# A change to a kernel

A Trainium2 kernel in raw Bass. Each change is traced through the code before it is run; then its result is given, and at the end why.

## The inputs

From the reference program:

~~~python
kernel_name = 'mk_conv_preact_d2_conv_nchw256_r4_45886f'
~~~

The reference program's inputs, by name, type and shape:

~~~text
x: float32 [8, 64, 16, 16]
L0_conv_W_qkv: float32 [256, 64]
L0_conv_b_qkv: float32 [256]
L0_conv_W1: float32 [32, 64]
L0_conv_b1: float32 [32]
L0_conv_W2: float32 [64, 32]
L0_conv_b2: float32 [64]
L0_conv_Wp: float32 [64, 64]
L0_conv_bp: float32 [64]
L1_conv_w_om: float32 [108, 64, 3, 3]
L1_conv_b_om: float32 [108]
L1_conv_w_dcn: float32 [64, 64, 3, 3]
~~~

## The kernel

This version passes the check below. Parts that the changes do not touch are left out, as marked.

~~~python
import concourse.bass as bass
from concourse import mybir
from contextlib import ExitStack
B, C, H, W = 8, 64, 16, 16
HW = H * W
HALVES = 2
J = B // HALVES
P = HALVES * C
N = J * HW
ALL = B * HW
TAPS = 9
PH, PW = H + 2, W + 2
HEADS, HD = 8, 8
SCALE = float(HD) ** -0.5
EPS = 1e-5
GC = 2
DG = 4
CG = C // DG
PAIRS = (TAPS + 1) // 2
OM = 3 * DG * TAPS
ND = DG * TAPS
STACK = 3 * ND
STRIP = 4
STRIPS = H // STRIP
WROWS = P // W
REACH = 2
SHIFTS = 5
FIRST_ROW = -(1 + REACH) - WROWS * (SHIFTS // 2)
SROWS = (STRIPS - 1) * STRIP + 2 + WROWS
TROWS = WROWS * (SHIFTS - 1) + SROWS
BANK = 512
OUTS = ALL // BANK
HF = HW // 2
CHUNKS = 3
TC = TAPS // CHUNKS
CONV = [0, 1, 2, 3]
TAPSTEPS = 6
CENTER = SHIFTS // 2
POOL_TAPS = 3
STEPS = 9
T = B * STEPS
RING = 12
HX = 6
LEAD = 4
BLOCKS = 5 * 3
WGROUPS = J * BLOCKS // 4
BY_POOL = (1, 3, 5, 7)
YW = [2 * HW, 2 * HW, HW]
MSLOT = 3 * BANK + 3 * HW
MASKS = {0: {4: 0, 8: 1}, 1: {0: 2, 2: 3, 4: 4, 8: 5}}
CHUNK, VALS = 6, 3
SEL_Y = {1: 0, 3: 1, 7: 2}
FINAL = 5
def bank_of(b):
    blk, kj = divmod(b, 3)
    ki, dp = divmod(blk, 2)
    return ki, dp, kj, 3 * ki + kj
def relu_count(t, pool):
    return sum((k % STEPS in BY_POOL) == pool for k in range(t + 1))
def seventh(i, m):
    at = i * STEPS + m - 1
    while at >= 0:
        i, m = divmod(at, STEPS)
        if m in SEL_Y and i + 1 < B:
            return "y", 3 * (i + 1) + SEL_Y[m] + 1
        if m == FINAL and i:
            return "f", i
        if m in MASKS[i % 2] and i // 2 + 1 < len(CONV):
            return "m", CHUNK * (i // 2 + 1) + MASKS[i % 2][m] + 1
        at -= 1
    return "y", 3
def bass_local_attention_then_deformable_conv(nc, x, cf, wom, sel16, rows16, out):
    fp32, bf16, fp16 = mybir.dt.float32, mybir.dt.bfloat16, mybir.dt.float16
    i32, u16 = mybir.dt.int32, mybir.dt.uint16
    ALU = mybir.AluOpType
    ACT = mybir.ActivationFunctionType
    AX = mybir.AxisListType
    KEPT = [("gnp", P), ("gnd", P), ("ident", P), ("wfin", PAIRS * C), ("fold", C), ("bias", 8), ("table", SHIFTS)]
    ATTENTION = [("wqkv", 4 * P), ("w1", P), ("w2", P), ("wp", P), ("headsum", 2 * 32)]
    with ExitStack() as ctx:
        def sb(name, shape, dt=fp32):
            return ctx.enter_context(nc.sbuf_tensor(name, shape, dt))
        def sem(name):
            return ctx.enter_context(nc.semaphore(name))
        def views(words, *names):
            out_, at = {}, 0
            for key, n in names:
                out_[key] = words[:, at:at + n]
                at += n
            assert at <= words.shape[1], (at, words.shape)
            return out_
        kept = sb("kept", [P, sum(n for _, n in KEPT)])
        cst = views(kept, *KEPT)
        gnp, gnd, ident, bias, table = (cst[k] for k in ("gnp", "gnd", "ident", "bias", "table"))
        bcast = sb("bcast", [P, (2 * DG + 2 * J) * P], fp16)
        minus_by = sb("minus_by", [P, 2 * DG * P], fp16)
        selx2 = sb("selx2", [STACK + 2, 2 * TAPS * P], bf16)
        sely = sb("s_sely", [STACK + 2, PAIRS * P], bf16)
        selm = sb("s_selm", [STACK + 2, 3 * P + 3 * C], bf16)
        wa = sb("wa", [P, 3 * C])
        wb = sb("wb", [P, 6 * C])
# ... lines 102 to 110 left out
        PAD = J * PH * PW
# ... lines 112 to 126 left out
        ATT = [("pooled", N), ("q", N), ("chans", N), ("hidden", N), ("img", PAD), ("kpad", PAD), ("hsum", J * PH * W),
# ... lines 128 to 132 left out
        xs, masks = v["xs"], v["masks"]
        hx = sb("hx_selx", [P, HX * BANK])
        selx = hx[0:STACK + 2, 0:TAPS * P // 2].bitcast(bf16)
        haty2 = sb("haty", [P, 2 * PAIRS * HW], fp16)
        haty = [haty2[:, k * PAIRS * HW:(k + 1) * PAIRS * HW] for k in range(2)]
        phi, plo = haty2[:, 0:TAPS * HF], haty2[:, TAPS * HF:2 * TAPS * HF]
        disty = sb("disty", [P, 2 * BANK])
        tall = sb("tall", [P, J * TROWS * W])
# ... lines 141 to 144 left out
        ybias = sb("ybias", [P, 1])
        x2seq = sb("x2seq", [C, ALL])
        ps = ctx.enter_context(nc.psum_tensor("ps", [P, 8 * BANK], fp32))
        def bank(i, n=1):
            return ps[:, i * BANK:(i + n) * BANK]
        def images(t, w=HW):
            return t[:, :].rearrange("p (j n) -> p j n", j=J)
        def padded(t):
            return t[:, :].rearrange("p (j r c) -> p j r c", j=J, r=PH)
        def shifted(t, tap):
            return padded(t)[:, :, tap // 3:tap // 3 + H, tap % 3:tap % 3 + W]
        def halfimages(ap, c):
            return grid(ap)[:, 2 * c:2 * c + 2]
        def grid(ap):
            return ap.rearrange("p (j r c) -> p j r c", j=J, r=H)
        def block_diagonal(n):
            return xs[:, n * P:(n + 1) * P]
        def transposed(g, d):
            return bank(g % 4)[0:C].rearrange("p (g d c) -> p g d c", d=2, c=CG)[:, :, d]
        def window_groups(g, d):
            rows = xs[d * C:(d + 1) * C, g * BANK:(g + 1) * BANK]
            return rows.rearrange("p (g d c) -> p g d c", d=2, c=CG)[:, :, d]
        def by_matrix(t, a, dp):
            return t[:, (2 * a + dp) * 2 * P:(2 * a + dp + 1) * 2 * P]
        def mask_columns(t, tap):
            return t[:, tap // 2 * P:(tap // 2 + 1) * P].rearrange("p (d e c) -> p e d c", d=DG, e=2)[:, tap % 2]
        def mask_slice(c, k):
            at = c % 2 * MSLOT
            if k < 3:
                return masks[:, at + k * BANK:at + (k + 1) * BANK]
            return masks[:, at + 3 * BANK + (k - 3) * HW:at + 3 * BANK + (k - 2) * HW]
        def mask_of(i, part):
            c, side_ = divmod(i, 2)
            at = c % 2 * MSLOT
            if part < 2:
                m = masks[:, at:at + 3 * BANK].rearrange("p (k i n) -> p k i n", k=3, i=2)[:, :, side_, part * HF:(part + 1) * HF]
            else:
                m = masks[:, at + 3 * BANK:at + MSLOT].rearrange("p (k i n) -> p k i n", k=3, i=2)[:, :, side_]
            return m.rearrange("p k (s n) -> p s k n", s=2)
        s_x = [sem("s_x0"), sem("s_x1")]
        s_cst, s_wom, s_sel, s_rows = sem("s_cst"), sem("s_wom"), sem("s_sel"), sem("s_rows")
        s_zero = sem("s_zero")
        s_bn = sem("s_bn")
        s_kept, s_bcast, s_byd, s_selxd = sem("s_kept"), sem("s_bcast"), sem("s_byd"), sem("s_selxd")
        s_perm, s_wtap, s_wzero, s_wfin = sem("s_perm"), sem("s_wtap"), sem("s_wzero"), sem("s_wfin")
        s_stats, s_pair, s_eps, s_rstd = sem("s_stats"), sem("s_pair"), sem("s_eps"), sem("s_rstd")
        s_pool, s_qkv, s_ev, s_chans = sem("s_pool"), sem("s_qkv"), sem("s_ev"), sem("s_chans")
# ... lines 192 to 200 left out
        s_stack = {k: [sem(f"s_{k}stack{n}") for n in range(len(CONV))] for k in "xym"}
        s_amaxed = sem("s_amaxed")
        s_amax, s_amaxT, s_choice = sem("s_amax"), sem("s_amaxT"), sem("s_choice")
        s_spread, s_minus, s_xszero = sem("s_spread"), sem("s_minus"), sem("s_xszero")
        s_staged, s_ybias = sem("s_staged"), sem("s_ybias")
        s_tr, s_xsa, s_xsd = sem("s_tr"), sem("s_xsa"), sem("s_xsd")
        s_mb, s_mask = sem("s_mb"), sem("s_mask")
        s_sely, s_absy, s_hiy, s_uy, s_loy = (sem(n) for n in ("s_sely", "s_absy", "s_hiy", "s_uy", "s_loy"))
# ... lines 209 to 213 left out
        PER = {s_selx: T, s_absx: T, s_hxa: relu_count(T - 1, False), s_hxp: relu_count(T - 1, True), s_by: T, s_mult: T,
# ... lines 215 to 217 left out
        def reach(eng, signal, n, it):
            if not isinstance(it, int):
                eng.wait_ge(signal, it * PER[signal] + n)
            elif n > 0:
                eng.wait_ge(signal, n)
        def settled(eng, it):
            if not isinstance(it, int):
                eng.sem_inc(s_settled, 1)
        QKV = [(0, 0), (1, 0), (0, 1), (1, 1), (3, 0), (3, 1), (2, 0), (2, 1)]
        QK = 4
        BORDER = [2, 0, 3, 1] + list(range(4, TAPS))
        PB = [4, 6, 0]
        block = ctx.enter_context(nc.Block())
        @block.sync
        def _(sp):
            for c in range(2):
                sp.dma_start(xin[:, c * BANK:(c + 1) * BANK], x[:, c * BANK:(c + 1) * BANK]).then_inc(s_x[c], 16)
            sp.dma_start(bcast[:, 2 * DG * P:], sel16["bcast"][:, 3 * DG * P:]).then_inc(s_bcast, 16)
            sp.dma_start(womt[:, :], wom).then_inc(s_wom, 16)
            sp.dma_start(selx.bitcast(u16), sel16["selx"]).then_inc(s_selxd, 16)
            by = sel16["bcast"][:, DG * P:3 * DG * P].rearrange("p (g d a q x) -> p g a q d x", g=2, d=2, a=2, q=2)
            for a in range(2):
                for dp in range(2):
                    for half in range(2):
                        dst = by_matrix(bcast, a, dp)[:, half * P:(half + 1) * P].rearrange("p (d x) -> p d x", d=2)
                        sp.dma_start(dst, by[:, dp, a, half]).then_inc(s_byd, 16)
            sp.dma_start(sely[:, :].bitcast(u16), sel16["sely"]).then_inc(s_sel, 16)
            for k in range(3):
                for a in range(2):
                    sp.dma_start(selm[:, k * P + a * C:k * P + (a + 1) * C].bitcast(u16).rearrange("p (d c) -> p d c", d=DG),
                                 mask_columns(sel16["selm"], 3 * a + k)).then_inc(s_sel, 16)
                sp.dma_start(selm[:, 3 * P + k * C:3 * P + (k + 1) * C].bitcast(u16).rearrange("p (d c) -> p d c", d=DG),
                             mask_columns(sel16["selm"], 6 + k)).then_inc(s_sel, 16)
            for k in "xym":
                sp.dma_start(stack[k][STACK:STACK + 2, :].bitcast(u16), rows16["x" if k == "x" else "y"]).then_inc(s_rows, 16)
            sp.wait_ge(s_x2, 2)
            for h in range(HALVES):
                sp.dma_start(x2seq[:, :].rearrange("c (j h n) -> c j h n", j=J, h=HALVES)[:, :, h, :],
                             images(x2)[h * C:(h + 1) * C]).then_inc(s_x2seq, 16)
            for n in CONV:
                sp.wait_ge(s_parts, n + 1)
                for k in "xym":
                    row = "myx".index(k)
                    for i in range(3):
                        sp.dma_start(stack[k][i * ND:(i + 1) * ND, n * BANK:(n + 1) * BANK],
                                     parts[row * ND:(row + 1) * ND, n % 2, i]).then_inc(s_stack[k][n], 16)
            for n, c in enumerate([OUTS - 1] + list(range(OUTS - 1))):
                sp.wait_ge(s_y, n + 1)
                sp.dma_start(out[:, c * BANK:(c + 1) * BANK], x2seq[:, c * BANK:(c + 1) * BANK]).then_inc(s_out, 16)
            sp.wait_ge(s_out, 16 * OUTS)
        @block.gpsimd
        def _(pool):
            nc.gpsimd.memset(img[:, :], 0.0).then_inc(s_zero, 1)
            nc.gpsimd.memset(hsum[:, :], 0.0).then_inc(s_zero, 1)
            nc.gpsimd.memset(minushalf[:, :], -0.5).then_inc(s_zero, 1)
            nc.gpsimd.memset(kpad[:, :], 0.0).then_inc(s_zero, 1)
            nc.gpsimd.memset(vpad[:, :], 0.0).then_inc(s_zero, 1)
            nc.gpsimd.memset(wb[:, :], 0.0).then_inc(s_wzero, 1)
            nc.gpsimd.memset(dup[0], 0.0).then_inc(s_zero, 1)
            nc.gpsimd.memset(dup[1], 0.0).then_inc(s_zero, 1)
            pool.wait_ge(s_zero, 7)
            pool.wait_ge(s_eps, 1)
            nc.gpsimd.tensor_tensor(rstd[:, :], vareps[:, :], minushalf[:, :], ALU.pow).then_inc(s_rstd, 1)
            pool.wait_ge(s_pool, 2)
            nc.gpsimd.memset(tall[:, :], 0.0).then_inc(s_zero, 1)
            for c in range(2):
                pool.wait_ge(s_ev, 2 + 2 * c)
                for t in range(TAPS - POOL_TAPS, TAPS):
                    nc.gpsimd.tensor_tensor(halfimages(prod[:, t * N:(t + 1) * N], c), halfimages(q[:, :], c),
                                            shifted(kpad, t)[:, 2 * c:2 * c + 2], ALU.mult).then_inc(s_prodpool, 1)
            pool.wait_ge(s_byd, 16 * 8)
            nc.gpsimd.tensor_scalar(minus_by[:, :], bcast[:, 0:2 * DG * P], -1.0, None, ALU.mult).then_inc(s_minus, 1)
            pool.wait_ge(s_log, 2 * TAPS)
            pool.wait_ge(s_down, 2)
            nc.gpsimd.memset(xs[:, :], 0.0).then_inc(s_xszero, 1)
            pool.wait_ge(s_ev, 8)
            for t in range(2):
                pool.wait_ge(s_pbcopy, t + 1)
                nc.gpsimd.tensor_tensor(grid(prod[:, t * N:(t + 1) * N]), grid(prod[:, t * N:(t + 1) * N]),
                                        shifted(vpad, t), ALU.mult).then_inc(s_pvpool, 1)
            pool.wait_ge(s_pvpool, 2)
            nc.gpsimd.tensor_tensor(prod[:, 0:N], prod[:, 0:N], prod[:, N:2 * N], ALU.add).then_inc(s_pvpool, 1)
            pool.wait_ge(s_pv, 6)
            nc.gpsimd.tensor_tensor(prod[:, 6 * N:7 * N], prod[:, 6 * N:7 * N], prod[:, 7 * N:8 * N],
                                    ALU.add).then_inc(s_pvpool, 1)
            pool.wait_ge(s_selxd, 16)
            for dp in range(2):
                for d2 in range(2):
                    at = (2 * dp + d2) * W
                    src = selx.rearrange("p (t c) -> p t c", t=TAPS)[:, :, at:at + W]
                    dst = selx2[:, dp * TAPS * P:(dp + 1) * TAPS * P].rearrange(
                        "p (t d r x) -> p t d r x", t=TAPS, d=2, r=4)[:, :, d2]
                    nc.gpsimd.tensor_copy(dst, src.unsqueeze(2).to_broadcast([STACK + 2, TAPS, 4, W])).then_inc(s_spread, 1)
            pool.wait_ge(s_eps, 2)
            nc.gpsimd.tensor_tensor(rstd[:, :], vareps[:, :], minushalf[:, :], ALU.pow).then_inc(s_rstd, 1)
            def low_y(i, e, hats, it):
                k, w = 3 * i + e, YW[e]
                reach(pool, s_hxp, hats, it)
                d = disty[C:P, k % 2 * BANK:k % 2 * BANK + w]
                hi = haty[i % 2][C:P, e * BANK:e * BANK + w]
                reach(pool, s_hiy, k + 1, it)
                settled(pool, it)
                nc.gpsimd.tensor_scalar(d, d, 1.0, 0.0, ALU.min, ALU.max).then_inc(s_uy, 1)
                reach(pool, s_uy, 2 * k + 1, it)
                settled(pool, it)
                nc.gpsimd.tensor_scalar(d, d, -1.0, 1.0, ALU.add, ALU.mult).then_inc(s_uy, 1)
                reach(pool, s_uy, 2 * k + 2, it)
                nc.gpsimd.tensor_tensor(hi, d, hi, ALU.add).then_inc(s_loy, 1)
            def minus_hat_x(t, lows, it):
                reach(pool, s_loy, lows, it)
                h = hx[:, t % HX * BANK:(t % HX + 1) * BANK]
                reach(pool, s_absx, t + 1, it)
                settled(pool, it)
                nc.gpsimd.tensor_scalar(h, h, 1.0, 0.0, ALU.min, ALU.max).then_inc(s_nearx, 1)
                reach(pool, s_nearx, relu_count(t, True), it)
                settled(pool, it)
                nc.gpsimd.tensor_scalar(h, h, -1.0, 1.0, ALU.add, ALU.mult).then_inc(s_hxp, 1)
            def sampling(it):
                for e in range(3):
# ... lines 337 to 359 left out
        def _(act):
# ... lines 361 to 381 left out
            def out_of_qkv(n):
                t, c = QKV[n]
                dst = {0: halfimages(q[:, :], c), 1: shifted(kpad, 4)[:, 2 * c:2 * c + 2],
                       2: shifted(vpad, 4)[:, 2 * c:2 * c + 2], 3: halfimages(chans[:, :], c)}[t]
                act.wait_ge(s_qkv, n + 1)
                nc.scalar.activation(dst, bank(2 * t + c).rearrange("p (j r c) -> p j r c", j=2, r=H), ACT.Identity,
                                     bias=bias[:, t:t + 1], scale=1.0 / TAPS).then_inc(s_ev, 1)
# ... lines 389 to 418 left out
            def offsets(n):
                act.wait_ge(s_conv, n + 1)
                if n >= 2:
                    act.wait_ge(s_amaxed, n - 1)
                o = om[:, n % 2 * BANK:(n % 2 + 1) * BANK]
                nc.scalar.activation(o, bank(4 + n % 2 * 2)[0:OM], ACT.Identity, bias=bias[0:OM, 7:8]).then_inc(s_omraw, 1)
                act.wait_ge(s_omraw, n + 1)
                nc.scalar.activation(o[0:ND], o[0:ND], ACT.Tanh, scale=0.5).then_inc(s_om, 1)
            def window_out(g, it):
                reach(act, s_tr, g + 1, it)
                for d in range(2):
                    ins = nc.scalar.copy(window_groups(g, d), transposed(g, d))
                ins.then_inc(s_xsa, 1)
            def mask_out(c, k, src, it):
                reach(act, s_mb, CHUNK * c + k + 1, it)
                if c >= 2:
                    reach(act, s_vals, VALS * 2 * (c - 1), it)
                nc.scalar.copy(mask_slice(c, k), src[:, 0:BANK if k < 3 else HW]).then_inc(s_mask, 1)
            def distance_y(i, e, it):
                k, w = 3 * i + e, YW[e]
                reach(act, s_sely, k + 1, it)
                reach(act, s_loy, k - 1, it)
                d = disty[:, k % 2 * BANK:k % 2 * BANK + w]
                nc.scalar.activation(d, bank(7)[:, 0:w], ACT.Abs, bias=ybias[:, :]).then_inc(s_absy, 1)
                reach(act, s_absy, k + 1, it)
                reach(act, s_by, STEPS * (i - 1), it)
                nc.scalar.activation(haty[i % 2][:, e * BANK:e * BANK + w], d, ACT.Relu, bias=1.0,
                                     scale=-1.0).then_inc(s_hiy, 1)
            def distance_x(t, it):
                h = hx[:, t % HX * BANK:(t % HX + 1) * BANK]
                reach(act, s_selx, t + 1, it)
                reach(act, s_mult, t - HX + 1, it)
                nc.scalar.activation(h, bank(5), ACT.Abs).then_inc(s_absx, 1)
                if t % STEPS not in BY_POOL:
                    reach(act, s_absx, t + 1, it)
                    nc.scalar.activation(h, h, ACT.Relu, bias=1.0, scale=-1.0).then_inc(s_hxa, 1)
            def sampling(it):
                for t in range(T):
                    i, m = divmod(t, STEPS)
                    if t + LEAD < T:
                        distance_x(t + LEAD, it)
                    if m in SEL_Y and i + 1 < B:
                        distance_y(i + 1, SEL_Y[m], it)
                    if m in MASKS[i % 2] and i // 2 + 1 < len(CONV):
                        mask_out(i // 2 + 1, MASKS[i % 2][m], bank(7), it)
            offsets(0)
            act.wait_ge(s_xszero, 1)
            for g in range(0, 8, 2):
                window_out(g, 0)
            offsets(1)
            for g in range(8, WGROUPS, 2):
                window_out(g, 0)
            offsets(2)
            act.wait_ge(s_ybias, 1)
            act.wait_ge(s_spread, 4)
            distance_y(0, 0, 0)
            distance_x(0, 0)
            distance_y(0, 1, 0)
# ... lines 477 to 486 left out
            with act.If(passes > 1):
                with act.Fori(1, passes) as it:
                    act.wait_ge(s_acc, it * B)
                    for g in range(0, WGROUPS, 2):
                        window_out(g, it)
                    for k in range(CHUNK):
                        mask_out(0, k, bank(k % 4), it)
                    act.wait_ge(s_ybias, it + 1)
                    for e in range(3):
                        distance_y(0, e, it)
                    for t in range(LEAD):
# ... lines 498 to 500 left out
        def _(dve):
            chain = [0]
            def link(ins):
                chain[0] += 1
                ins.then_inc(s_dve, 1)
                dve.wait_ge(s_dve, chain[0])
            def norm_stats(src, j):
                for i in (j, j + 1):
                    nc.vector.bn_stats(halfstat[:, 6 * i:6 * i + 6], src[:, i * HW:(i + 1) * HW]).then_inc(s_bn, 1)
                n = bn[0] = bn[0] + 2
                dve.wait_ge(s_bn, n)
                for i in (j, j + 1):
                    nc.vector.bn_aggr(meanvar[:, 2 * i:2 * i + 2], halfstat[:, 6 * i:6 * i + 6]).then_inc(s_stats, 1)
            def norm(src, n):
                dve.wait_ge(s_pair, n)
                link(nc.vector.tensor_copy(pair[:, :], bank(7)[:, 0:4 * J]))
                gap = pair[:, 2 * J:4 * J].rearrange("p (j s) -> p j s", s=2)[:, :, 0]
                var = pair[:, 0:2 * J].rearrange("p (j s) -> p j s", s=2)[:, :, 1]
                link(nc.vector.tensor_tensor(gap2[:, :], gap, gap, ALU.mult))
                nc.vector.scalar_tensor_tensor(vareps[:, :], gap2[:, :], EPS, var, ALU.add, ALU.add).then_inc(s_eps, 1)
                dve.wait_ge(s_rstd, n)
            def normalise(dst, src, j, rows=slice(0, P)):
                return nc.vector.tensor_scalar(dst, grid(src[:, :])[rows, j], pair[rows, 2 * j:2 * j + 1],
                                               rstd[rows, j:j + 1], ALU.subtract, ALU.mult)
# ... lines 525 to 533 left out
            for c in range(2):
# ... lines 535 to 540 left out
                link(nc.vector.tensor_tensor(po, hs[:, :, 0:H, :], hs[:, :, 1:H + 1, :], ALU.add))
                nc.vector.tensor_tensor(po, po, hs[:, :, 2:H + 2, :], ALU.add).then_inc(s_pool, 1)
            dve.wait_ge(s_kept, 16)
            nc.vector.tensor_scalar(b2half[:, :], bias[:, 5:6], 0.5, None, ALU.mult).then_inc(s_chans, 1)
            for c in range(2):
                dve.wait_ge(s_ev, 2 + 2 * c)
                for t in range(TAPS - POOL_TAPS):
                    nc.vector.tensor_tensor(halfimages(prod[:, t * N:(t + 1) * N], c), halfimages(q[:, :], c),
                                            shifted(kpad, t)[:, 2 * c:2 * c + 2], ALU.mult).then_inc(s_prod, 1)
            dve.wait_ge(s_log, 2 * TAPS)
            logits = ps[:, 0:TAPS * HF].rearrange("p (t n) -> p t n", t=TAPS)
# ... lines 552 to 560 left out
            for k in range(CHUNKS):
                taps = slice(k * TC, (k + 1) * TC)
                nc.vector.tensor_tensor(d3[:, taps], d3[:, taps], den[:, :].unsqueeze(1).to_broadcast([P, TC, HF]),
                                        ALU.mult).then_inc(s_prob, 1)
            for k in range(CHUNKS):
                dve.wait_ge(s_hi, k + 1)
# ... lines 567 to 570 left out
            def pv_sum(a, b, n):
                dve.wait_ge(s_pv, n)
                nc.vector.tensor_tensor(prod[:, a * N:(a + 1) * N], prod[:, a * N:(a + 1) * N],
                                        prod[:, b * N:(b + 1) * N], ALU.add).then_inc(s_pvsum, 1)
# ... lines 575 to 608 left out
            def offset_parts(n):
                dve.wait_ge(s_om, n + 1)
                if n >= 2:
                    for k in "xym":
                        dve.wait_ge(s_stack[k][n - 2], 16 * 3)
                o = om[:, n % 2 * BANK:(n % 2 + 1) * BANK]
                part = [parts[:, n % 2, i] for i in range(3)]
                link(nc.vector.tensor_copy(part[0], o))
                link(nc.vector.tensor_tensor(rest, o, part[0], ALU.subtract))
                link(nc.vector.tensor_copy(part[1], rest))
                nc.vector.tensor_tensor(part[2], rest, part[1], ALU.subtract).then_inc(s_parts, 1)
                nc.vector.tensor_reduce(amax[:, n:n + 1], o, AX.X, ALU.max,
                                        apply_absolute_value=True).then_inc(s_amaxed, 1)
            def window_out(g, it):
                reach(dve, s_tr, g + 1, it)
                for d in range(2):
                    ins = nc.vector.tensor_copy(window_groups(g, d), transposed(g, d))
                ins.then_inc(s_xsd, 1)
# ... lines 627 to 643 left out
            def values(i, part, it):
                reach(dve, s_chunk, CHUNK * i + 2 * part + 2, it)
                if part == 0:
                    reach(dve, s_mask, CHUNK * (i // 2) + 3, it)
                    reach(dve, s_fin, i, it)
                if part == 2:
                    reach(dve, s_mask, CHUNK * (i // 2) + 6, it)
                w = 6 * C
                sums = bank(6 if part == 1 else 4)[:, 0:w].rearrange("p (s k n) -> p s k n", s=2, k=3)
                dst = vals[:, part * w:(part + 1) * w].rearrange("p (s k n) -> p s k n", s=2, k=3)
                nc.vector.tensor_tensor(dst, sums, mask_of(i, part), ALU.mult).then_inc(s_vals, 1)
            def accumulate(i, it):
                reach(dve, s_fin, i + 1, it)
                a = acc[:, i * HW:(i + 1) * HW]
                if isinstance(it, int):
                    nc.vector.tensor_copy(a, bank(7)[:, 0:HW]).then_inc(s_acc, 1)
                else:
                    nc.vector.tensor_tensor(a, bank(7)[:, 0:HW], a, ALU.add).then_inc(s_acc, 1)
            def farthest():
                dve.wait_ge(s_amaxT, 1)
                link(nc.vector.tensor_reduce(far[0:1, 0:1], bank(6)[0:1, 0:OM], AX.X, ALU.max))
                link(nc.vector.tensor_scalar(far[0:1, 1:2], far[0:1, 0:1], float(REACH), float(SHIFTS - 1), ALU.is_gt,
                                             ALU.mult))
                nc.vector.tensor_scalar(choice[0:1, 0:1], far[0:1, 1:2], 1.0, None, ALU.add).then_inc(s_choice, 1)
            def sampling(it):
                for t in range(T):
# ... lines 670 to 681 left out
                values(B - 1, 1, it)
                values(B - 1, 2, it)
                accumulate(B - 1, it)
            nc.vector.tensor_copy(ybias[:, :], table[:, 0:1]).then_inc(s_ybias, 1)
            dve.wait_ge(s_xszero, 1)
            offset_parts(0)
            for g in range(1, 8, 2):
# ... lines 689 to 694 left out
            dve.wait_ge(s_amaxed, len(CONV))
            nc.vector.tensor_reduce(amax[:, len(CONV):], amax[:, 0:len(CONV)], AX.X, ALU.max).then_inc(s_amax, 1)
            sampling(0)
            dve.wait_ge(s_choice, 1)
            passes = dve.value_load(choice[0:1, 0:1], min_val=1, max_val=SHIFTS)
            with dve.If(passes > 1):
                with dve.Fori(1, passes) as it:
                    dve.wait_ge(s_acc, it * B)
                    nc.vector.tensor_copy(ybias[:, :], table[:, bass.ds(nc.s_assert_within(it, 0, SHIFTS - 1), 1)]
                                          ).then_inc(s_ybias, 1)
                    for g in range(1, WGROUPS, 2):
                        window_out(g, it)
# ... lines 707 to 709 left out
            def sums(c, rows):
                return acc[rows, :].rearrange("p (h j n) -> p j h n", h=HALVES, j=J)[:, c]
# ... lines 712 to 719 left out
        def _(pe):
            def pair_stats(n):
                pe.wait_ge(s_stats, n * J)
                nc.tensor.matmul(bank(7)[:, 0:2 * J], gnp, meanvar[:, :], start=True, stop=True)
                nc.tensor.matmul(bank(7)[:, 2 * J:4 * J], gnd, meanvar[:, :], start=True, stop=True).then_inc(s_pair, 1)
            def dense(dst, w, src, c, signal):
                nc.tensor.matmul(bank(dst + c), w, src[:, c * BANK:(c + 1) * BANK], start=True, stop=True).then_inc(signal, 1)
            def keep_warm(products):
                for _ in range(products):
                    nc.tensor.matmul(bank(3), ident, kept[:, 0:BANK], start=True, stop=True)
# ... lines 730 to 737 left out
            def qkv(t, c):
                pe.wait_ge(s_pool, c + 1)
                dense(2 * t, cst["wqkv"][:, t * P:(t + 1) * P], pooled, c, s_qkv)
# ... lines 741 to 743 left out
            def logits(t, c, n):
                if t < TAPS - POOL_TAPS:
                    pe.wait_ge(s_prod, n)
                else:
                    pe.wait_ge(s_prodpool, n)
                for part in range(2):
                    for j in (2 * c, 2 * c + 1):
                        ins = nc.tensor.matmul(ps[32 * j:32 * j + 32, t * HF:(t + 1) * HF],
                                               cst["headsum"][:, 32 * part:32 * part + 32],
                                               prod[:, t * N + j * HW + part * HF:][:, 0:HF], start=(part == 0),
                                               stop=(part == 1), skip_group_check=True)
                ins.then_inc(s_log, 1)
# ... lines 756 to 771 left out
            pe.wait_ge(s_gate, 2)
            pe.wait_ge(s_bcast, 16)
            def pv_total(t, signal, count):
                pe.wait_ge(signal, count)
                for c in range(2):
                    ins = nc.tensor.matmul(bank(2 + c), ident, prod[:, t * N + c * BANK:][:, 0:BANK],
                                           start=(t == 2), stop=(t == 6))
                    if t == 6:
                        ins.then_inc(s_att, 1)
            for pos, t in enumerate(BORDER):
# ... lines 782 to 786 left out
                    else:
                        pe.wait_ge(s_pv, before - 1)
                for i in range(2 * J):
                    c = (2 * DG + i) * P
                    for prob in (phi, plo):
                        ins = nc.tensor.matmul(ps[:, PB[pos % 3] * BANK + i * HF:][:, 0:HF], bcast[:, c:c + P],
                                               prob[:, t * HF:(t + 1) * HF], start=(prob is phi), stop=(prob is plo))
# ... lines 794 to 804 left out
            def convolve(n, k):
                h, j = n // 2, n % 2 * 2
                ky, single = divmod(k, 2)
                if k == 0:
                    if h == 0:
                        pe.wait_ge(s_dup0, n + 1)
                    else:
                        pe.wait_ge(s_dup1, 2)
                    if n >= 2:
                        pe.wait_ge(s_omraw, n - 1)
                ins = nc.tensor.matmul(bank(4 + n % 2 * 2)[0:OM], womt[:, k * OM:(k + 1) * OM],
                                       shifted(dup[h], 3 * ky + 2 * single)[:, j:j + 2], start=(k == 0),
                                       stop=(k == TAPSTEPS - 1))
                if k == TAPSTEPS - 1:
                    ins.then_inc(s_conv, 1)
            def windows(g, src, first_row, it):
                if g >= 4:
                    if g % 2 == 0:
                        reach(pe, s_xsa, (g - 4) // 2 + 1, it)
                    else:
                        reach(pe, s_xsd, (g - 5) // 2 + 1, it)
                settled(pe, it)
                for k in range(4):
                    j, w = divmod(4 * g + k, BLOCKS)
                    row = first_row + w // 3 * STRIP + w % 3
                    ins = nc.tensor.transpose(bank(g % 4)[0:C, k * P:(k + 1) * P],
                                              images(src)[:, j, row * W:(row + STRIP) * W], ident)
                ins.then_inc(s_tr, 1)
            def spread_mask(c, k, dst, it):
                if isinstance(it, int) and k == 0:
                    pe.wait_ge(s_stack["m"][c], 16 * 3)
                src = stack["m"][:, c * BANK:(c + 1) * BANK]
                if k < 3:
                    nc.tensor.matmul(dst, selm[:, k * P:(k + 1) * P], src, start=True, stop=True).then_inc(s_mb, 1)
                    return
                w = selm[:, 3 * P + (k - 3) * C:3 * P + (k - 2) * C]
                for half in range(2):
                    ins = nc.tensor.matmul(dst[half * C:(half + 1) * C, 0:HW], w,
                                           src.rearrange("p (i h n) -> p h i n", i=2, h=2)[:, half], start=True, stop=True)
                ins.then_inc(s_mb, 1)
            def select_y(i, e, it):
                if isinstance(it, int) and e == 0 and i % 2 == 0:
                    pe.wait_ge(s_stack["y"][i // 2], 16 * 3)
                for k in range(YW[e] // HW):
                    p = 2 * e + k
                    ins = nc.tensor.matmul(bank(7)[:, k * HW:(k + 1) * HW], sely[:, p * P:(p + 1) * P],
                                           stack["y"][:, i * HW:(i + 1) * HW], start=True, stop=True)
                ins.then_inc(s_sely, 1)
            def select_x(t, it):
                i, m = divmod(t, STEPS)
                if isinstance(it, int) and t % (2 * STEPS) == 0:
                    pe.wait_ge(s_stack["x"][i // 2], 16 * 3)
                reach(pe, s_absx, t, it)
                for k in range(2):
                    ki, dp, kj, tap = bank_of(2 * m + k)
                    at = (dp * TAPS + tap) * P
                    ins = nc.tensor.matmul(bank(5)[:, k * HW:(k + 1) * HW], selx2[:, at:at + P],
                                           stack["x"][:, i * HW:(i + 1) * HW], start=True, stop=True)
                ins.then_inc(s_selx, 1)
            def spread_y(t, it):
                i, m = divmod(t, STEPS)
                reach(pe, s_mult, t - 1, it)
                if m in (0, 3, 7):
                    reach(pe, s_loy, 3 * i + (0, 3, 7).index(m) + 1, it)
                for k in range(2):
                    ki, dp, kj, tap = bank_of(2 * m + k)
                    p, a = divmod(tap, 2)
                    rows = by_matrix(minus_by if m in BY_POOL else bcast, a, dp)
                    for half in range(2):
                        at = (t % 2 * 2 + k) * BANK + half * HW
                        ins = nc.tensor.matmul(ps[:, at:at + HW], rows[:, half * P:(half + 1) * P],
                                               haty[i % 2][:, p * HW:(p + 1) * HW], start=True, stop=True)
                ins.then_inc(s_by, 1)
            def sampled(i, b, half, s):
                at = (2 * STEPS * i + b) % (2 * RING) * BANK
                return smp[:, at:at + 3 * BANK].rearrange("p (k q s n) -> p q s k n", k=3, q=2, s=STRIPS)[:, half, s]
            def window_of(i, row, ki, dp):
                h, j = divmod(i, J)
                n = j * BLOCKS + row * 3 + ki
                return block_diagonal(n)[:, h * C + dp * 32:h * C + dp * 32 + 32]
# ... lines 885 to 918 left out
                def upper(h, kj, start):
                    return nc.tensor.matmul(out_[h].rearrange("p (s n) -> p s n", s=STRIPS), wa[:, kj * C:(kj + 1) * C],
                                            both[:, kj], start=start, stop=False, skip_group_check=True)
                def below(h, kj, top, stop=False):
                    at = (2 * kj + top) * C
                    return nc.tensor.matmul(out_[h][:, top * HF:(top + 1) * HF].rearrange("p (s n) -> p s n", s=2),
                                            wb[:, at:at + C], lower[:, kj], start=False, stop=stop, skip_group_check=True)
# ... lines 926 to 934 left out
            def bank7_free(i, m, it):
                kind, n = seventh(i, m)
                reach(pe, {"y": s_absy, "f": s_acc, "m": s_mask}[kind], n, it)
# ... lines 938 to 981 left out
                windows(8 + k, tall, WROWS * CENTER, 0)
            windows(WGROUPS - 1, tall, WROWS * CENTER, 0)
            pe.wait_ge(s_rows, 16 * 3)
            pe.wait_ge(s_sel, 16 * 10)
            pe.wait_ge(s_byd, 16 * 8)
            pe.wait_ge(s_spread, 4)
            pe.wait_ge(s_minus, 1)
            select_y(0, 0, 0)
            select_x(0, 0)
            convolve(3, 0)
            pe.wait_ge(s_absy, 1)
            select_y(0, 1, 0)
            select_x(1, 0)
            convolve(3, 1)
            pe.wait_ge(s_absy, 2)
            select_y(0, 2, 0)
            select_x(2, 0)
# ... lines 999 to 1041 left out
def _layout(a):
    import numpy as np
    def diag(w):
        o = np.zeros((HALVES * w.shape[0], HALVES * w.shape[1]), np.float32)
        for h in range(HALVES):
            o[h * w.shape[0]:(h + 1) * w.shape[0], h * w.shape[1]:(h + 1) * w.shape[1]] = w
        return np.pad(o, ((0, P - o.shape[0]), (0, P - o.shape[1])))
    def rows(v):
        v = np.concatenate([v] * HALVES)
        return np.pad(v, (0, P - v.shape[0]))
# ... lines 1052 to 1071 left out
    bias = np.stack([rows(bq[:, t]) for t in range(4)] + [
        rows(a["L0_conv_b1"]), rows(a["L0_conv_b2"]), rows(a["L0_conv_bp"]),
        np.pad(a["L1_conv_b_om"][order], (0, P - OM))], axis=1)
    table = np.tile([-float(WROWS) * (s - CENTER) for s in (2, 0, 1, 3, 4)], (P, 1))
# ... lines 1076 to 1078 left out
    sely, selx, selm = (np.zeros((STACK + 2, n, P), np.float32) for n in (PAIRS, TAPS, PAIRS))
# ... lines 1080 to 1099 left out
    bx, by = np.zeros((P, DG, P)), np.zeros((P, DG, 2, P))
# ... lines 1101 to 1108 left out
    def bf16_bits(v):
        return (v.astype(np.float32).view(np.uint32) >> 16).astype(np.uint16)
# ... lines 1111 to 1119 left out
def kernel(**inputs):
# ... lines 1121 to 1125 left out
    d = {k: nc.dram_tensor("in_" + k, v.shape, mybir.dt.from_np(v.dtype), kind="ExternalInput").ap() for k, v in arrays.items()}
    out = nc.dram_tensor("out", (C, ALL), mybir.dt.float32, kind="ExternalOutput").ap()
# ... lines 1128 to 1134 left out
~~~

## The check

Each version is built for the chip and then run in the instruction-level simulator with its race detector on. The run must end, and the outputs must be finite and agree with the reference within bounds. A version can fail by a data race, a semaphore race, a deadlock, NaN or inf, wrong values, a read of memory that it has not written, or a refusal by the build. The simulator fills memory that was never written with NaN and refuses most reads of bytes that still belong to an earlier tile.

## Change 1, to the kernel above

~~~diff
--- before.py
+++ after.py
@@ -44,7 +44,8 @@
 LEAD = 4
 BLOCKS = 5 * 3
 WGROUPS = J * BLOCKS // 4
-BY_POOL = (1, 3, 5, 7)
+BY_POOL = (1, 2, 5, 7, 8)
+YTILES = 5
 YW = [2 * HW, 2 * HW, HW]
 MSLOT = 3 * BANK + 3 * HW
 MASKS = {0: {4: 0, 8: 1}, 1: {0: 2, 2: 3, 4: 4, 8: 5}}
@@ -92,10 +93,12 @@
         kept = sb("kept", [P, sum(n for _, n in KEPT)])
         cst = views(kept, *KEPT)
         gnp, gnd, ident, bias, table = (cst[k] for k in ("gnp", "gnd", "ident", "bias", "table"))
-        bcast = sb("bcast", [P, (2 * DG + 2 * J) * P], fp16)
-        minus_by = sb("minus_by", [P, 2 * DG * P], fp16)
+        bcast = sb("bcast", [P, 2 * J * P], fp16)
+        same_row = sb("same_row", [P, CG])
+        by_row = {s: sb(f"by_row{s}", [P, 2 * P], fp16) for s in "+-"}
+        low_row = sb("low_row", [P, 1])
         selx2 = sb("selx2", [STACK + 2, 2 * TAPS * P], bf16)
-        sely = sb("s_sely", [STACK + 2, PAIRS * P], bf16)
+        sely2 = sb("sely2", [STACK + 2, YTILES * P], bf16)
         selm = sb("s_selm", [STACK + 2, 3 * P + 3 * C], bf16)
         wa = sb("wa", [P, 3 * C])
         wb = sb("wb", [P, 6 * C])
@@ -133,8 +136,9 @@
         xs, masks = v["xs"], v["masks"]
         hx = sb("hx_selx", [P, HX * BANK])
         selx = hx[0:STACK + 2, 0:TAPS * P // 2].bitcast(bf16)
-        haty2 = sb("haty", [P, 2 * PAIRS * HW], fp16)
-        haty = [haty2[:, k * PAIRS * HW:(k + 1) * PAIRS * HW] for k in range(2)]
+        sely = hx[0:STACK + 2, TAPS * P // 2:(TAPS + PAIRS) * P // 2].bitcast(bf16)
+        haty2 = sb("haty", [P, 2 * YTILES * HW], fp16)
+        haty = [haty2[:, k * YTILES * HW:(k + 1) * YTILES * HW] for k in range(2)]
         phi, plo = haty2[:, 0:TAPS * HF], haty2[:, TAPS * HF:2 * TAPS * HF]
         disty = sb("disty", [P, 2 * BANK])
         tall = sb("tall", [P, J * TROWS * W])
@@ -164,8 +168,6 @@
         def window_groups(g, d):
             rows = xs[d * C:(d + 1) * C, g * BANK:(g + 1) * BANK]
             return rows.rearrange("p (g d c) -> p g d c", d=2, c=CG)[:, :, d]
-        def by_matrix(t, a, dp):
-            return t[:, (2 * a + dp) * 2 * P:(2 * a + dp + 1) * 2 * P]
         def mask_columns(t, tap):
             return t[:, tap // 2 * P:(tap // 2 + 1) * P].rearrange("p (d e c) -> p e d c", d=DG, e=2)[:, tap % 2]
         def mask_slice(c, k):
@@ -185,7 +187,7 @@
         s_cst, s_wom, s_sel, s_rows = sem("s_cst"), sem("s_wom"), sem("s_sel"), sem("s_rows")
         s_zero = sem("s_zero")
         s_bn = sem("s_bn")
-        s_kept, s_bcast, s_byd, s_selxd = sem("s_kept"), sem("s_bcast"), sem("s_byd"), sem("s_selxd")
+        s_kept, s_bcast, s_byrow, s_selxd = sem("s_kept"), sem("s_bcast"), sem("s_byrow"), sem("s_selxd")
         s_perm, s_wtap, s_wzero, s_wfin = sem("s_perm"), sem("s_wtap"), sem("s_wzero"), sem("s_wfin")
         s_stats, s_pair, s_eps, s_rstd = sem("s_stats"), sem("s_pair"), sem("s_eps"), sem("s_rstd")
         s_pool, s_qkv, s_ev, s_chans = sem("s_pool"), sem("s_qkv"), sem("s_ev"), sem("s_chans")
@@ -201,7 +203,7 @@
         s_stack = {k: [sem(f"s_{k}stack{n}") for n in range(len(CONV))] for k in "xym"}
         s_amaxed = sem("s_amaxed")
         s_amax, s_amaxT, s_choice = sem("s_amax"), sem("s_amaxT"), sem("s_choice")
-        s_spread, s_minus, s_xszero = sem("s_spread"), sem("s_minus"), sem("s_xszero")
+        s_spread, s_xszero = sem("s_spread"), sem("s_xszero")
         s_staged, s_ybias = sem("s_staged"), sem("s_ybias")
         s_tr, s_xsa, s_xsd = sem("s_tr"), sem("s_xsa"), sem("s_xsd")
         s_mb, s_mask = sem("s_mb"), sem("s_mask")
@@ -232,16 +234,10 @@
         def _(sp):
             for c in range(2):
                 sp.dma_start(xin[:, c * BANK:(c + 1) * BANK], x[:, c * BANK:(c + 1) * BANK]).then_inc(s_x[c], 16)
-            sp.dma_start(bcast[:, 2 * DG * P:], sel16["bcast"][:, 3 * DG * P:]).then_inc(s_bcast, 16)
+            sp.dma_start(bcast[:, :], sel16["bcast"][:, 3 * DG * P:]).then_inc(s_bcast, 16)
             sp.dma_start(womt[:, :], wom).then_inc(s_wom, 16)
             sp.dma_start(selx.bitcast(u16), sel16["selx"]).then_inc(s_selxd, 16)
-            by = sel16["bcast"][:, DG * P:3 * DG * P].rearrange("p (g d a q x) -> p g a q d x", g=2, d=2, a=2, q=2)
-            for a in range(2):
-                for dp in range(2):
-                    for half in range(2):
-                        dst = by_matrix(bcast, a, dp)[:, half * P:(half + 1) * P].rearrange("p (d x) -> p d x", d=2)
-                        sp.dma_start(dst, by[:, dp, a, half]).then_inc(s_byd, 16)
-            sp.dma_start(sely[:, :].bitcast(u16), sel16["sely"]).then_inc(s_sel, 16)
+            sp.dma_start(sely.bitcast(u16), sel16["sely"]).then_inc(s_selxd, 16)
             for k in range(3):
                 for a in range(2):
                     sp.dma_start(selm[:, k * P + a * C:k * P + (a + 1) * C].bitcast(u16).rearrange("p (d c) -> p d c", d=DG),
@@ -285,8 +281,6 @@
                 for t in range(TAPS - POOL_TAPS, TAPS):
                     nc.gpsimd.tensor_tensor(halfimages(prod[:, t * N:(t + 1) * N], c), halfimages(q[:, :], c),
                                             shifted(kpad, t)[:, 2 * c:2 * c + 2], ALU.mult).then_inc(s_prodpool, 1)
-            pool.wait_ge(s_byd, 16 * 8)
-            nc.gpsimd.tensor_scalar(minus_by[:, :], bcast[:, 0:2 * DG * P], -1.0, None, ALU.mult).then_inc(s_minus, 1)
             pool.wait_ge(s_log, 2 * TAPS)
             pool.wait_ge(s_down, 2)
             nc.gpsimd.memset(xs[:, :], 0.0).then_inc(s_xszero, 1)
@@ -300,7 +294,12 @@
             pool.wait_ge(s_pv, 6)
             nc.gpsimd.tensor_tensor(prod[:, 6 * N:7 * N], prod[:, 6 * N:7 * N], prod[:, 7 * N:8 * N],
                                     ALU.add).then_inc(s_pvpool, 1)
-            pool.wait_ge(s_selxd, 16)
+            pool.wait_ge(s_selxd, 16 * 2)
+            for tap in range(TAPS):
+                ki, kj = divmod(tap, 3)
+                src = sely[:, tap // 2 * P + tap % 2 * 32:][:, 0:32].rearrange("p (d c) -> p d c", d=2)
+                dst = sely2[:, ki * 6 * 32:(ki * 6 + 6) * 32].rearrange("p (d k a c) -> p k d a c", d=2, k=3, a=2)[:, kj]
+                nc.gpsimd.tensor_copy(dst, src.unsqueeze(2).to_broadcast([STACK + 2, 2, 2, CG])).then_inc(s_spread, 1)
             for dp in range(2):
                 for d2 in range(2):
                     at = (2 * dp + d2) * W
@@ -313,8 +312,8 @@
             def low_y(i, e, hats, it):
                 k, w = 3 * i + e, YW[e]
                 reach(pool, s_hxp, hats, it)
-                d = disty[C:P, k % 2 * BANK:k % 2 * BANK + w]
-                hi = haty[i % 2][C:P, e * BANK:e * BANK + w]
+                d = disty[:, k % 2 * BANK:k % 2 * BANK + w]
+                hi = haty[i % 2][:, e * BANK:e * BANK + w]
                 reach(pool, s_hiy, k + 1, it)
                 settled(pool, it)
                 nc.gpsimd.tensor_scalar(d, d, 1.0, 0.0, ALU.min, ALU.max).then_inc(s_uy, 1)
@@ -439,10 +438,13 @@
                 reach(act, s_sely, k + 1, it)
                 reach(act, s_loy, k - 1, it)
                 d = disty[:, k % 2 * BANK:k % 2 * BANK + w]
-                nc.scalar.activation(d, bank(7)[:, 0:w], ACT.Abs, bias=ybias[:, :]).then_inc(s_absy, 1)
+                if isinstance(it, int):
+                    nc.scalar.activation(d, bank(7)[:, 0:w], ACT.Abs).then_inc(s_absy, 1)
+                else:
+                    nc.scalar.activation(d, bank(7)[:, 0:w], ACT.Abs, bias=ybias[:, :]).then_inc(s_absy, 1)
                 reach(act, s_absy, k + 1, it)
                 reach(act, s_by, STEPS * (i - 1), it)
-                nc.scalar.activation(haty[i % 2][:, e * BANK:e * BANK + w], d, ACT.Relu, bias=1.0,
+                nc.scalar.activation(haty[i % 2][:, e * BANK:e * BANK + w], d, ACT.Relu, bias=low_row[:, :],
                                      scale=-1.0).then_inc(s_hiy, 1)
             def distance_x(t, it):
                 h = hx[:, t % HX * BANK:(t % HX + 1) * BANK]
@@ -469,8 +471,8 @@
             for g in range(8, WGROUPS, 2):
                 window_out(g, 0)
             offsets(2)
-            act.wait_ge(s_ybias, 1)
-            act.wait_ge(s_spread, 4)
+            act.wait_ge(s_spread, 4 + TAPS)
+            act.wait_ge(s_byrow, 5)
             distance_y(0, 0, 0)
             distance_x(0, 0)
             distance_y(0, 1, 0)
@@ -491,7 +493,7 @@
                         window_out(g, it)
                     for k in range(CHUNK):
                         mask_out(0, k, bank(k % 4), it)
-                    act.wait_ge(s_ybias, it + 1)
+                    act.wait_ge(s_ybias, it)
                     for e in range(3):
                         distance_y(0, e, it)
                     for t in range(LEAD):
@@ -541,6 +543,14 @@
                 link(nc.vector.tensor_tensor(po, hs[:, :, 0:H, :], hs[:, :, 1:H + 1, :], ALU.add))
                 nc.vector.tensor_tensor(po, po, hs[:, :, 2:H + 2, :], ALU.add).then_inc(s_pool, 1)
             dve.wait_ge(s_kept, 16)
+            link(nc.vector.tensor_reduce(same_row[:, :], ident.rearrange("p (k c) -> p c k", c=CG), AX.X, ALU.add))
+            for sign, by in ((1.0, by_row["+"]), (-1.0, by_row["-"])):
+                for half in range(2):
+                    src = same_row[:, :].rearrange("p (d q r) -> p d q r", d=2, q=2)[:, :, half]
+                    nc.vector.tensor_scalar(by[:, half * P:(half + 1) * P].rearrange("p (d r x) -> p d r x", d=2, r=4),
+                                            src.unsqueeze(3).to_broadcast([P, 2, 4, W]), sign, None, ALU.mult).then_inc(s_byrow, 1)
+            low = ident.rearrange("p (k a c) -> p a k c", k=4, a=2)[:, 1]
+            nc.vector.tensor_reduce(low_row[:, :], low, AX.XY, ALU.add).then_inc(s_byrow, 1)
             nc.vector.tensor_scalar(b2half[:, :], bias[:, 5:6], 0.5, None, ALU.mult).then_inc(s_chans, 1)
             for c in range(2):
                 dve.wait_ge(s_ev, 2 + 2 * c)
@@ -682,7 +692,6 @@
                 values(B - 1, 1, it)
                 values(B - 1, 2, it)
                 accumulate(B - 1, it)
-            nc.vector.tensor_copy(ybias[:, :], table[:, 0:1]).then_inc(s_ybias, 1)
             dve.wait_ge(s_xszero, 1)
             offset_parts(0)
             for g in range(1, 8, 2):
@@ -787,7 +796,7 @@
                     else:
                         pe.wait_ge(s_pv, before - 1)
                 for i in range(2 * J):
-                    c = (2 * DG + i) * P
+                    c = i * P
                     for prob in (phi, plo):
                         ins = nc.tensor.matmul(ps[:, PB[pos % 3] * BANK + i * HF:][:, 0:HF], bcast[:, c:c + P],
                                                prob[:, t * HF:(t + 1) * HF], start=(prob is phi), stop=(prob is plo))
@@ -846,8 +855,8 @@
                 if isinstance(it, int) and e == 0 and i % 2 == 0:
                     pe.wait_ge(s_stack["y"][i // 2], 16 * 3)
                 for k in range(YW[e] // HW):
-                    p = 2 * e + k
-                    ins = nc.tensor.matmul(bank(7)[:, k * HW:(k + 1) * HW], sely[:, p * P:(p + 1) * P],
+                    tile = 2 * e + k
+                    ins = nc.tensor.matmul(bank(7)[:, k * HW:(k + 1) * HW], sely2[:, tile * P:(tile + 1) * P],
                                            stack["y"][:, i * HW:(i + 1) * HW], start=True, stop=True)
                 ins.then_inc(s_sely, 1)
             def select_x(t, it):
@@ -864,16 +873,16 @@
             def spread_y(t, it):
                 i, m = divmod(t, STEPS)
                 reach(pe, s_mult, t - 1, it)
-                if m in (0, 3, 7):
-                    reach(pe, s_loy, 3 * i + (0, 3, 7).index(m) + 1, it)
-                for k in range(2):
-                    ki, dp, kj, tap = bank_of(2 * m + k)
-                    p, a = divmod(tap, 2)
-                    rows = by_matrix(minus_by if m in BY_POOL else bcast, a, dp)
-                    for half in range(2):
+                if m in (0, 4, 8):
+                    reach(pe, s_loy, 3 * i + m // 4 + 1, it)
+                by = by_row["+" if m in BY_POOL else "-"]
+                for half in range(2):
+                    for k in range(2):
+                        tile, row = divmod(2 * m + k, 4)
+                        rows = slice(row * 32, (row + 1) * 32)
                         at = (t % 2 * 2 + k) * BANK + half * HW
-                        ins = nc.tensor.matmul(ps[:, at:at + HW], rows[:, half * P:(half + 1) * P],
-                                               haty[i % 2][:, p * HW:(p + 1) * HW], start=True, stop=True)
+                        ins = nc.tensor.matmul(ps[:, at:at + HW], by[rows, half * P:(half + 1) * P],
+                                               haty[i % 2][rows, tile * HW:(tile + 1) * HW], start=True, stop=True)
                 ins.then_inc(s_by, 1)
             def sampled(i, b, half, s):
                 at = (2 * STEPS * i + b) % (2 * RING) * BANK
@@ -982,10 +991,9 @@
                 windows(8 + k, tall, WROWS * CENTER, 0)
             windows(WGROUPS - 1, tall, WROWS * CENTER, 0)
             pe.wait_ge(s_rows, 16 * 3)
-            pe.wait_ge(s_sel, 16 * 10)
-            pe.wait_ge(s_byd, 16 * 8)
-            pe.wait_ge(s_spread, 4)
-            pe.wait_ge(s_minus, 1)
+            pe.wait_ge(s_sel, 16 * 9)
+            pe.wait_ge(s_spread, 4 + TAPS)
+            pe.wait_ge(s_byrow, 4)
             select_y(0, 0, 0)
             select_x(0, 0)
             convolve(3, 0)
~~~

### Trace

1. The hunks, in order.
- `BY_POOL` becomes (1, 2, 5, 7, 8), and `YTILES = 5` is new.
- `bcast` shrinks, `minus_by` goes, and `same_row`, `by_row`, `low_row` and `sely2` ([110, 640] bf16) arrive.
- `sely` moves into `hx`; `haty2` is sized by `YTILES`; `by_matrix` goes.
- `s_byrow` replaces `s_byd`; `s_minus` goes.
- SP: `bcast` loads whole, the eight by DMAs go, and `sely` now counts on `s_selxd`.
- Pool: the negation goes, nine copies build `sely2`, and `low_y` takes all partitions.
- ACT: the first pass has no `ybias`, the Relu bias is `low_row`, and the waits change.
- DVE: builds `same_row`, `by_row`, `low_row`; the first `ybias` copy goes.
- PE: the `bcast` offset drops, `select_y` reads `sely2`, `spread_y` uses 32-row slices, and the waits change.

2. Do the moved `sely` bytes collide with anything? `selx` takes words 0 to 575 of `hx` and `sely` takes 576 to 895, which is (9+5)*128/2 = 896, within 3072. The two loads both count on `s_selxd`, and Pool waits `16 * 2`, the full total, so both have landed. `distance_x` later overwrites `hx`; ACT first waits `s_spread, 4 + TAPS` = 13, which is 9 new copies plus 4 old. Closed by that wait.

3. Are `phi` and `plo` still inside `haty2`? They need 2*9*128 = 2304 columns; `haty2` has 2*5*256 = 2560, as before because PAIRS is also 5. Closed.

4. The DVE additions. `dve.wait_ge(s_kept, 16)` precedes the read of `ident`. `same_row` is made inside `link`, which waits for completion, so the four `by_row` writes read settled data; this matters because the Trainium skill's VectorE page says a same-engine read after write needs a semaphore. Those four writes plus `low_row` make `s_byrow` 5. ACT waits 5 and PE waits 4. All increments come from DVE, whose queue the PSUM page calls strict FIFO, so count 4 covers the matrices PE reads. Source shape [P,2,4] unsqueezed to [P,2,4,16] matches the 128-column destination. Closed.

5. Signs. For rows with a = 0, `low_row` is 0, so the Relu gives 0 and `low_y` leaves minus the rounded hat. For a = 1 it leaves rounded hat minus hat. The sum is minus the hat. Pool's x hat is negative too, so "+" for `BY_POOL` gives a positive product and "-" for the others does as well. The first table entry is s = 2 = `CENTER`, that is 0, so dropping the bias in the first pass changes nothing. In later passes `it` = 1 expects `s_ybias` 1, now the first increment. Closed.

6. `spread_y` row tiles. At m=0, b = 0 and 1: tile 0, rows 0:32 and 32:64, into banks 0 and 1. At m=1: rows 64:96 and 96:128, into banks 2 and 3. At m=8: tile 4, rows 0:32 and 32:64. Do two row tiles meet in one bank? Within a step, k fixes both row and bank. A reuse of the bank pair waits `s_mult, t - 1`; t=10 (rows 64 to 127, banks 0 and 1) waits for 9, so t=8 has been consumed. Waits at m = 0, 4, 8 ask for e = 0, 1, 2, and tiles 0-1, 2-3, 4 belong to those. Closed.

7. Who writes all of `sely2`? The only named writer is the new Pool loop. Its destination is `sely2[:, ki * 6 * 32:(ki * 6 + 6) * 32]`.
- tap 0: ki=0, kj=0, columns inside 0:192.
- tap 4: ki=1, kj=1, inside 192:384.
- tap 8: ki=2, kj=2, inside 384:576.

Each tap fills d=2, a=2, c=16, 64 columns; nine taps fill 576. The tensor has 5*128 = 640. Columns 576:640 receive nothing.

8. Does anything read 576:640? `select_y` with e=2 has `YW[2] // HW` = 1 trip, `tile = 2 * e + k` = 4, and takes `sely2[:, tile * P:(tile + 1) * P]` = columns 512:640. The prologue issues `select_y(0, 2, 0)` unconditionally. Could a memset elsewhere cover them? `sely2` is a new name and the diff shows no memset of it; unchanged left-out lines cannot name it. The tensor is its own `sb` allocation, not a view of a zeroed buffer. In the old code the whole 640-column `sely` came by DMA, padding included; the padding is now lost.

9. Consequence. The weights of that matmul hold 64 never-written columns on all 110 rows. Output partitions 64 to 127 of bank 7 become NaN, and `distance_y(0, 2, 0)` carries them into `disty` and `haty`. `spread_y` at m=8 uses only rows 0:64, so the final output would not need them, but the read itself is of unwritten bytes.

10. Remaining places. Pool's and ACT's `sampling` prologues are partly left out, and `_layout` is partly left out, so the exact order of hats against `s_hxp` and the row order of `sely` stay unjudged. The `sely` DMA wait moved out of `s_sel`, whose nine remaining loads match `16 * 9`.

11. Forecast: the first certain fault is the stationary read of `sely2[:, 576:640]` in `select_y(0, 2, 0)`, on every schedule. It would be reported as a read of never-written memory, with the NaN that follows as the nearest alternative label.

Verdict before the run: it reads memory that it has not written, or goes out of bounds (chance of passing: 5 in 100).

### Result

The version read memory that it had not written, or went out of bounds.

~~~text
RuntimeError: Attempt to read data for sbuf tensor sely2 (id: 13) accessed memory that's partially uninitialized
~~~

## Trying a fix

Steps 7 and 8 found this fault: the message's partially uninitialized `sely2` is their tensor, with columns 576:640 unwritten; the message itself names no column. A repair can define them before `select_y` reads them, counted in `s_spread`; a Pool memset beside the copies does so.

~~~diff
--- before.py
+++ after.py
@@ -296,4 +296,5 @@
                                     ALU.add).then_inc(s_pvpool, 1)
             pool.wait_ge(s_selxd, 16 * 2)
+            nc.gpsimd.memset(sely2[:, TAPS * 2 * 32:], 0.0).then_inc(s_spread, 1)
             for tap in range(TAPS):
                 ki, kj = divmod(tap, 3)
@@ -472,5 +473,5 @@
                 window_out(g, 0)
             offsets(2)
-            act.wait_ge(s_spread, 4 + TAPS)
+            act.wait_ge(s_spread, 5 + TAPS)
             act.wait_ge(s_byrow, 5)
             distance_y(0, 0, 0)
@@ -993,5 +994,5 @@
             pe.wait_ge(s_rows, 16 * 3)
             pe.wait_ge(s_sel, 16 * 9)
-            pe.wait_ge(s_spread, 4 + TAPS)
+            pe.wait_ge(s_spread, 5 + TAPS)
             pe.wait_ge(s_byrow, 4)
             select_y(0, 0, 0)
~~~

The memset fills the 64 missing columns, disjoint from the copies, and both waits now ask for all 14 increments, so the weights are whole and `hx` stays safe. The unused half of the last tile becomes finite. No allocation grows. The remaining risk is a second fault that the first hid, in the new Pool ordering or the row order of `sely`, which rest on left-out lines. Chance of passing: 85 in 100.

The patched version passed the check.

The run confirms that defining columns 576:640 and raising both waits removes the refusal in the simulator. The patch cures the read of unwritten bytes and keeps the whole change, at the price of one more Pool memset; the memset could also stand earlier in Pool's stream. The forecast's open risks, which rest on left-out lines, did not show in the simulator. The raised waits were not tested apart from the memset.

## Why change 1 failed

The rule that decides the case, that memory must be written before it is read, comes from the stated check. Before the change one DMA filled all 640 columns of `sely`, the unused half of the last tile included.

By the printed code only the checker objects. A weight column feeds its own output partition, so the unwritten columns reach partitions 64 to 127 of tile 4, while `spread_y` at m = 8 reads rows 0:64. By the printed code the memset therefore satisfies the check and changes no value that reaches the output. No chip run is shown.

The trace in hindsight. The trace's forecast was right, and steps 7 and 8 decided it. Recounted and agreeing: 896 words of `hx`, 2304 within 2560 for `phi` and `plo`, 9 + 4 = 13 on `s_spread` before the patch, 4 and 5 on `s_byrow`, nine loads on `s_sel`, and the row and bank pairs of step 6. The NaN in step 9 was not seen, because the simulator refused the read first. Step 10 left the order of hats against `s_hxp` and the row order of `sely` open on left-out lines; the pass of the patched version answers these for the simulator only, since it keeps the same lines.

To carry over. When a table loaded whole by DMA is replaced by one rebuilt on chip in slices, count the columns the slices write against all the columns that its readers take, including those of a last tile that is only half used.
